# A change to a kernel

A Trainium2 kernel in Tile for eight cores. Each change is traced through the code before it is run; then its result is given, and at the end why.

## The inputs

From the reference program:

~~~python
kernel_name = 'mk_conv_seq_d1_conv_nhwc256_a1ae2d'
~~~

The reference program's inputs, by name, type and shape, before any split over the cores:

~~~text
x: bfloat16 [8, 80, 80, 256]
L0_conv_decay_h: bfloat16 [8, 80, 80]
L0_conv_decay_w: bfloat16 [8, 80, 80]
L0_conv_qkv_w: bfloat16 [256, 768]
L0_conv_qkv_b: bfloat16 [768]
L0_conv_proj_w: bfloat16 [256, 256]
L0_conv_proj_b: bfloat16 [256]
L0_conv_ln1_g: bfloat16 [256]
L0_conv_ln1_b: bfloat16 [256]
L0_conv_ln2_g: bfloat16 [256]
L0_conv_ln2_b: bfloat16 [256]
L0_conv_ffn_w1: bfloat16 [256, 512]
L0_conv_ffn_b1: bfloat16 [512]
L0_conv_ffn_w2: bfloat16 [512, 256]
L0_conv_ffn_b2: bfloat16 [256]
L0_conv_gamma: bfloat16 [256]
~~~

## The kernel

This version passes the check below.

~~~python
from contextlib import ExitStack
import concourse.bass as bass
import concourse.tile as tile
from concourse import mybir
from concourse.libnrt import PhysicalAddress
from concourse.replica_groups import get_cc_xor_peer_info
BF = mybir.dt.bfloat16
F32 = mybir.dt.float32
ALU = mybir.AluOpType
ACTF = mybir.ActivationFunctionType
ENG = mybir.EngineType
H = 80
C = 256
NH = 8
NG = 10
GR = 8
GT = GR * H
NT = GT // 128
EPS = 1e-5
NS = 3
ND = 7 - NS
def input_shard_spec():
    return {"x": (("core_a", "core_b", "hbm"), None, None, None)}
def kernel(tc, ins, outs):
    nc = tc.nc
    x = ins["x"]
    out = outs[0]
    p_ = lambda k: ins["L0_conv_" + k]
    xscr = nc.dram_tensor("xscr", [NG, GT, C], BF)
    vscr = nc.dram_tensor("vscr", [H * H, C], BF)
    recv = [nc.dram_tensor(f"recv{g}", [1 + ND, GT, C], BF) for g in range(NG)]
    own = [nc.dram_tensor(f"own{g}", [GT, C], BF) for g in range(NG)]
    with (
        tc.tile_pool(name="const", bufs=1) as cp,
        tc.tile_pool(name="big", bufs=1) as bp,
        ExitStack() as es,
    ):
        xp = es.enter_context(tc.tile_pool(name="xin", bufs=8))
        xs = {}
        def load_x(g):
            xs[g] = xp.tile([128, NT, C], BF, name="xin")
            nc.sync.dma_start(out=xs[g][:], in_=x[0, g * GR:(g + 1) * GR, :, :].flatten()
                              .rearrange("(j p c) -> p j c", p=128, c=C))
        for g in range(4):
            load_x(g)
        st_cm = tc.tile_pool(name="setup", bufs=1)
        st0 = st_cm.__enter__()
        ps_cm = tc.psum_pool(name="psetup", bufs=2)
        pmm = ps_cm.__enter__()
        ident = cp.tile([128, 128], BF, name="ident")
        idf = st0.tile([128, 128], F32, name="idf")
        nc.gpsimd.memset(idf[:], 1.0)
        nc.gpsimd.affine_select(
            out=idf[:], in_=idf[:], pattern=[[-1, 128]], compare_op=ALU.is_equal,
            fill=0.0, base=0, channel_multiplier=1,
        )
        nc.gpsimd.tensor_copy(ident[:], idf[:])
        wqr = st0.tile([128, 2, 768], BF, name="wqr")
        nc.sync.dma_start(out=wqr[:], in_=p_("qkv_w")[:, :].rearrange("(k p) n -> p k n", p=128))
        vecs = {}
        for nm in ("ln1_g", "ln1_b", "ln2_g", "ln2_b"):
            t = cp.tile([128, 2], BF, name=nm)
            nc.scalar.dma_start(out=t[:], in_=p_(nm)[:].rearrange("(k p) -> p k", p=128))
            vecs[nm] = t
        wpr = st0.tile([128, 2, C], BF, name="wpr")
        nc.sync.dma_start(out=wpr[:], in_=p_("proj_w")[:, :].rearrange("(k p) n -> p k n", p=128))
        w1r = st0.tile([128, 2, 512], BF, name="w1r")
        nc.sync.dma_start(out=w1r[:], in_=p_("ffn_w1")[:, :].rearrange("(k p) n -> p k n", p=128))
        w2 = cp.tile([128, 4, C], BF, name="w2")
        nc.sync.dma_start(out=w2[:], in_=p_("ffn_w2")[:, :].rearrange("(k p) n -> p k n", p=128))
        qkb_in = cp.tile([128, 4], BF, name="qkb_in")
        nc.scalar.dma_start(out=qkb_in[:], in_=p_("qkv_b")[0:512].rearrange("(k p) -> p k", p=128))
        b1_in = cp.tile([128, 4], BF, name="b1_in")
        nc.scalar.dma_start(out=b1_in[:], in_=p_("ffn_b1")[:].rearrange("(k p) -> p k", p=128))
        def bcast(nm, pool, src):
            t = pool.tile([128, C], BF, name=nm)
            nc.scalar.dma_start(out=t[:], in_=src.partition_broadcast(128))
            return t
        vb_in = bcast("vb_in", st0, p_("qkv_b")[512:768])
        pb_in = bcast("pb_in", st0, p_("proj_b")[:])
        gam = bcast("gam", st0, p_("gamma")[:])
        b2 = bcast("b2", cp, p_("ffn_b2")[:])
        wq = cp.tile([128, 2, 768], BF, name="wq")
        w1 = cp.tile([128, 2, 512], BF, name="w1")
        wpj = cp.tile([128, 2, C], BF, name="wpj")
        pb = cp.tile([128, C], BF, name="pb")
        g32 = cp.tile([128, 4], F32, name="g32")
        nc.vector.tensor_copy(g32[:, 0:2], vecs["ln1_g"][:])
        nc.vector.tensor_copy(g32[:, 2:4], vecs["ln2_g"][:])
        for k in range(2):
            nc.vector.tensor_scalar(wq[:, k, :], wqr[:, k, :], g32[:, k:k + 1], None, ALU.mult)
            nc.vector.tensor_scalar(w1[:, k, :], w1r[:, k, :], g32[:, 2 + k:3 + k], None, ALU.mult)
            nc.vector.scalar_tensor_tensor(wpj[:, k, :], wpr[:, k, :], 0.5, gam[:], ALU.mult, ALU.mult)
        nc.vector.tensor_tensor(pb[:], pb_in[:], gam[:], ALU.mult)
        bb = st0.tile([128, 2, 128], BF, name="bb")
        nc.vector.tensor_copy(bb[:], vecs["ln1_b"][:].unsqueeze(2).to_broadcast([128, 2, 128]))
        qkb = cp.tile([128, 4], F32, name="qkb")
        b1 = cp.tile([128, 4], F32, name="b1")
        vb = cp.tile([128, C], F32, name="vb")
        pt = pmm.tile([128, 2, 512], F32, name="pt", tag="mm")
        for m in range(4):
            for k in range(2):
                nc.tensor.matmul(pt[:, 0, m:m + 1], lhsT=wqr[:, k, m * 128:(m + 1) * 128],
                                 rhs=vecs["ln1_b"][:, k:k + 1], start=(k == 0), stop=(k == 1))
        for m in range(4):
            for k in range(2):
                nc.tensor.matmul(pt[:, 1, m:m + 1], lhsT=w1r[:, k, m * 128:(m + 1) * 128],
                                 rhs=vecs["ln2_b"][:, k:k + 1], start=(k == 0), stop=(k == 1))
        nc.vector.tensor_tensor(qkb[:], pt[:, 0, 0:4], qkb_in[:], ALU.add)
        nc.vector.tensor_tensor(b1[:], pt[:, 1, 0:4], b1_in[:], ALU.add)
        pt2 = pmm.tile([128, 2, 512], F32, name="pt2", tag="mm")
        for k in range(2):
            nc.tensor.matmul(pt2[:, 0, 0:C], lhsT=bb[:, k, :], rhs=wqr[:, k, 512:768],
                             start=(k == 0), stop=(k == 1))
        nc.vector.tensor_tensor(vb[:], pt2[:, 0, 0:C], vb_in[:], ALU.add)
        dM, dR = {}, {}
        for nm in ("decay_w", "decay_h"):
            draw = st0.tile([H, NH, H], BF, name=nm + "_raw")
            nc.sync.dma_start(out=draw[:], in_=p_(nm)[:, :, :].rearrange("n h k -> h n k"))
            d = cp.tile([128, 4, H], BF, name=nm + "_M")
            d16 = cp.tile([128, H], BF, name=nm + "_R")
            pd = pmm.tile([128, NH, 128], BF, name="pd", tag="mm")
            for n in range(NH):
                hb = 64 * (n // 4)
                nc.tensor.transpose(pd[hb:hb + 64, n % 4, 0:H], draw[:, n, 0:64], ident[:H, :H],
                                    tile_position=(0, hb))
            dr16 = st0.tile([H, NH, 16], BF, name=nm + "_r16")
            nc.vector.tensor_copy(dr16[:], draw[:, :, 64:80])
            nc.tensor.transpose(pd[:, 4, 0:H], dr16[:].rearrange("q n k -> q (n k)"), ident[:H, :H])
            nc.vector.tensor_copy(d[:], pd[:, 0:4, 0:H])
            nc.vector.tensor_copy(d16[:], pd[:, 4, 0:H])
            dM[nm], dR[nm] = d, d16
        nh = cp.tile([128, NT], F32, name="nh")
        nc.gpsimd.memset(nh[:], -0.5)
        st_cm.__exit__(None, None, None)
        ps_cm.__exit__(None, None, None)
        wp = es.enter_context(tc.tile_pool(name="work", bufs=2))
        sp = es.enter_context(tc.tile_pool(name="small", bufs=3))
        psc = es.enter_context(tc.psum_pool(name="psc", bufs=2))
        pmm = es.enter_context(tc.psum_pool(name="pmm", bufs=4))
        nh = cp.tile([128, NT], F32, name="nh")
        nc.gpsimd.memset(nh[:], -0.5)
        qT = bp.tile([128, 2, H * H], BF, name="qT")
        kT = bp.tile([128, 2, H * H], BF, name="kT")
        oTr = bp.tile([128, 2, H * H], BF, name="oTr")
        NV = 2
        slots = [cp.tile([H, NS, GR * C], BF, name=f"slot{i}") for i in range(2)]
        k16s = [cp.tile([128, 2 * 1088], BF, name=f"k16_{i}") for i in range(2)]
        v16s = [cp.tile([128, 2 * GR, C], BF, name=f"v16_{i}") for i in range(NV)]
        for t in k16s:
            nc.gpsimd.memset(t[:].bitcast(F32), 0.0)
        for t in v16s:
            nc.gpsimd.memset(t[:].rearrange("p a b -> p (a b)").bitcast(F32), 0.0)
        class Stats:
            def __init__(self, src):
                self.src = src
                self.st = sp.tile([128, NT, 6], F32, name="st")
                self.mv = sp.tile([128, NT, 2], F32, name="mv")
            def stats(self, js):
                for j in js:
                    nc.vector.bn_stats(self.st[:, j, :], self.src[:, j, :])
            def finish(self):
                mv = self.mv
                for j in range(NT):
                    nc.vector.bn_aggr(mv[:, j, :], self.st[:, j, :])
                rs = sp.tile([128, NT], F32, name="rs")
                nm = sp.tile([128, NT], F32, name="nm")
                nc.gpsimd.tensor_scalar(rs[:], mv[:, :, 1], EPS, None, ALU.add)
                nc.gpsimd.tensor_tensor(rs[:], rs[:], nh[:], ALU.pow)
                nc.gpsimd.tensor_tensor(nm[:], mv[:, :, 0], rs[:], ALU.mult)
                nc.gpsimd.tensor_scalar(nm[:], nm[:], -1.0, None, ALU.mult)
                return Norm((self.src, rs, nm))
        def ln_all(src):
            t = Stats(src)
            t.stats(range(NT))
            n = t.finish()
            n(range(NT), False)
            return n.z
        class Norm:
            def __init__(self, stats):
                self.src, self.rs, self.nm = stats
                self.z = wp.tile([128, NT, C], BF, name="z")
            def __call__(self, js, act):
                for j in js:
                    if act:
                        nc.scalar.activation(self.z[:, j, :], self.src[:, j, :], ACTF.Identity,
                                             bias=self.nm[:, j:j + 1], scale=self.rs[:, j:j + 1])
                    else:
                        nc.vector.tensor_scalar(self.z[:, j, :], self.src[:, j, :], self.rs[:, j:j + 1],
                                                self.nm[:, j:j + 1], ALU.mult, ALU.add)
        def transposes(z):
            zT = wp.tile([128, 2, GT], BF, name="zT")
            for k in range(2):
                pz = pmm.tile([128, 1024], BF, name="pz", tag="mm")
                for j in range(NT):
                    nc.tensor.transpose(pz[:, j * 128:(j + 1) * 128], z[:, j, k * 128:(k + 1) * 128], ident[:])
                nc.scalar.copy(zT[:, k, :], pz[:, 0:GT])
            return zT
        def chan_major(w, zT, chunks, emit):
            for m, i in chunks:
                ps = pmm.tile([128, 512], F32, name="ps", tag="mm")
                for k in range(2):
                    nc.tensor.matmul(ps[:, 0:320], lhsT=w[:, k, m * 128:(m + 1) * 128],
                                     rhs=zT[:, k, i * 320:(i + 1) * 320], start=(k == 0), stop=(k == 1))
                emit(m, i, ps[:, 0:320])
        TJ = ((0, 2), (2, 2), (4, 1))
        def tok_major(lhs, nk, rhs, chunks, emit):
            for j0, nj in chunks:
                ps = pmm.tile([128, 2, C], F32, name="psv", tag="mm")
                for j in range(nj):
                    for k in range(nk):
                        nc.tensor.matmul(ps[:, j, :], lhsT=lhs[:, k, (j0 + j) * 128:(j0 + j + 1) * 128],
                                         rhs=rhs(k), start=(k == 0), stop=(k == nk - 1))
                emit(j0, nj, ps[:, 0:nj, :])
        def build_k16(t, src):
            v = t[:].rearrange("p (h q) -> p h q", h=2)[:, :, 0:1024].rearrange("p h (s c) -> p h s c", c=128)
            for r in range(4):
                nc.gpsimd.tensor_copy(v[32 * r:32 * r + 32, :, :, 16 * r:16 * r + 16], src[32 * r:32 * r + 32])
        def load_v(vg):
            vm = wp.tile([128, GR, 128], BF, name="vm", bufs=3)
            for half in range(2):
                nc.sync.dma_start(out=vm[64 * half:64 * half + 64], in_=vg[0:64, :, half * 128:half * 128 + 128])
            return vm
        def load_v16(v16, vg, ns):
            for n in range(NH):
                nc.sync.dma_start(out=v16[16 * n:16 * n + 16, 0:ns, 32 * n:32 * n + 32],
                                  in_=vg[64:80, :, 32 * n:32 * n + 32])
        def mask(dst, src, dec, via_act):
            if via_act:
                raw = wp.tile([128, 640], BF, name="raw", bufs=3)
                rv = raw[:].rearrange("p (a b) -> p a b", a=2)
                nc.scalar.copy(rv, src)
                src = rv
            return lambda: nc.vector.tensor_tensor(dst, src.rearrange("p r (s q) -> p r s q", q=H), dec, ALU.mult)
        class Att:
            def __init__(self, kmain, k16, qhalf, dm, dr, vm, v16, evac):
                self.kmain, self.k16, self.qhalf, self.dm, self.dr = kmain, k16, qhalf, dm, dr
                self.vm, self.v16, self.evac = vm, v16, evac
                self.Ps = {}
            def rem(self):
                s16 = psc.tile([128, 2, 512], F32, name="sc")
                for s in range(GR):
                    for half in range(2):
                        nc.tensor.matmul(s16[:, s // 4, (s % 4) * H:(s % 4 + 1) * H],
                                         lhsT=self.k16[:, half * 1024 + s * 128:half * 1024 + (s + 1) * 128],
                                         rhs=self.qhalf(half, s), start=(half == 0), stop=(half == 1))
                self.P16 = wp.tile([128, GR, H], BF, name="P16")
                self.m16 = mask(self.P16[:].rearrange("p (a s) q -> p a s q", a=2), s16[:, :, 0:320],
                     self.dr[:].unsqueeze(1).unsqueeze(1).to_broadcast([128, 2, 4, H]), True)
            def main(self, sub, pair, via_act=True):
                sc = psc.tile([128, 2, 512], F32, name="sc")
                for s in range(4):
                    for r2 in range(2):
                        for half in range(2):
                            r = pair * 2 + r2
                            nc.tensor.matmul(sc[64 * half:64 * half + 64, r2, s * H:(s + 1) * H],
                                             lhsT=self.kmain(half, r, sub * 4 + s),
                                             rhs=self.qhalf(half, sub * 4 + s)[32 * r:32 * r + 32],
                                             start=True, stop=True, tile_position=(32 * r, 64 * half))
                P = wp.tile([128, 2, 4, H], BF, name="P", bufs=8)
                m = mask(P[:], sc[:, :, 0:320],
                     self.dm[:, 2 * pair:2 * pair + 2, :].unsqueeze(2).to_broadcast([128, 2, 4, H]),
                     via_act)
                self.Ps[sub, pair] = P
                return m
            def av16(self, sub):
                self.av = av = [pmm.tile([128, 512], F32, name="av", tag="mm") for _ in range(2)]
                for half in range(2):
                    for s in range(4):
                        nc.tensor.matmul(av[half][:, s * H:(s + 1) * H],
                                         lhsT=self.v16[:, sub * 4 + s, half * 128:half * 128 + 128],
                                             rhs=self.P16[:, sub * 4 + s, :], start=(s == 0), stop=False,
                                             skip_group_check=True)
            def avmain(self, sub):
                av = self.av
                for s in range(4):
                    for r in range(4):
                        for half in range(2):
                            nc.tensor.matmul(av[half][32 * r:32 * r + 32, s * H:(s + 1) * H],
                                                 lhsT=self.vm[64 * half:64 * half + 64, sub * 4 + s, 32 * r:32 * r + 32],
                                                 rhs=self.Ps[sub, r // 2][64 * half:64 * half + 64, r % 2, s, :],
                                                 start=False, stop=(s == 3), tile_position=(64 * half, 32 * r),
                                                 skip_group_check=True)
                for half in range(2):
                    self.evac(sub, half, av[half][:, 0:4 * H])
        def vpart(g, zT, vsb, chunks):
            def emit_v(j0, nj, ps):
                nc.vector.tensor_tensor(vsb[:, j0:j0 + nj, :], ps,
                                        vb[:].unsqueeze(1).to_broadcast([128, nj, C]), ALU.add)
            tok_major(zT, 2, lambda k: wq[:, k, 512:768], chunks, emit_v)
        def vmove(g, vsb):
            t0 = g * GT
            nc.sync.dma_start(out=vscr[t0:t0 + GT, :].rearrange("(j p) c -> p j c", p=128), in_=vsb[:])
            vg = vscr[t0:t0 + GT, :].rearrange("(r w) c -> w r c", w=H)
            vm = load_v(vg)
            v16 = v16s[(g // 2) % 2][:, (g % 2) * GR:(g % 2 + 1) * GR, :]
            load_v16(v16, vg, GR)
            return vm, v16
        def new_x():
            return xp.tile([128, NT, C], BF, name="xin")
        QKC = [(m, i) for m in (2, 3, 0, 1) for i in range(2)]
        def qkpart(g, zT, chunks):
            t0 = g * GT
            def emit_qk(m, i, ps):
                dst = qT if m < 2 else kT
                nc.scalar.activation(dst[:, m % 2, t0 + i * 320:t0 + (i + 1) * 320], ps,
                                     ACTF.Identity, bias=qkb[:, m:m + 1])
            chan_major(wq, zT, chunks, emit_qk)
        def row_k16(g):
            t0 = g * GT
            k16 = k16s[g % 2]
            build_k16(k16, kT[:, :, t0:t0 + GT].rearrange("p h (s k) -> p h s k", k=H)[:, :, :, 64:80])
            return k16
        def row_att(g, vv, k16):
            t0 = g * GT
            def evac_row(sub, half, av):
                nc.scalar.copy(oTr[:, half, t0 + sub * 320:t0 + (sub + 1) * 320], av)
            return Att(
                lambda half, r, s: kT[32 * r:32 * r + 32, half, t0 + s * H:t0 + s * H + 64],
                k16, lambda half, s: qT[:, half, t0 + s * H:t0 + (s + 1) * H],
                dM["decay_w"], dR["decay_w"], *vv, evac_row)
        es.enter_context(tc.manual_schedule(engines={ENG.PE, ENG.Pool, ENG.SP, ENG.Activation, ENG.DVE}))
        zT = transposes(ln_all(xs[0]))
        vsb = new_x()
        vpart(0, zT, vsb, TJ)
        vv = vmove(0, vsb)
        z1 = ln_all(xs[1])
        qkpart(0, zT, QKC)
        k16 = row_k16(0)
        zT = transposes(z1)
        t = Stats(xs[2])
        t.stats(range(NT))
        nz = t.finish()
        for g in range(NG):
            at = row_att(g, vv, k16)
            n1, n2, n3 = g + 1 < NG, g + 2 < NG, g + 3 < NG
            if g + 4 < NG:
                load_x(g + 4)
            vsb = new_x() if n1 else None
            m0 = at.main(0, 0)
            m1 = at.main(0, 1)
            if n1:
                vpart(g + 1, zT, vsb, TJ[0:1])
            m0()
            if n1:
                vpart(g + 1, zT, vsb, TJ[1:2])
            m1()
            if n1:
                qkpart(g + 1, zT, QKC[0:1])
                vpart(g + 1, zT, vsb, TJ[2:3])
                vv = vmove(g + 1, vsb)
            nc.sync.dma_start(out=xscr[g, :, :].rearrange("(h w) c -> h (w c)", h=H),
                              in_=x[0, :, g * GR:(g + 1) * GR, :].rearrange("h w c -> h (w c)"))
            m2 = at.main(1, 0)
            m3 = at.main(1, 1, False)
            if n2:
                nz((0, 1), False)
            m2()
            m3()
            if n1:
                qkpart(g + 1, zT, QKC[1:4])
                k16 = row_k16(g + 1)
            if n2:
                nz((2, 3, 4), False)
            at.rem()
            if n1:
                qkpart(g + 1, zT, QKC[4:6])
            at.m16()
            if n1:
                qkpart(g + 1, zT, QKC[6:7])
            if n3:
                t = Stats(xs[g + 3])
                t.stats(range(NT))
            at.av16(0)
            at.avmain(0)
            if n1:
                qkpart(g + 1, zT, QKC[7:8])
            at.av16(1)
            at.avmain(1)
            if n2:
                zT = transposes(nz.z)
            if n3:
                nz = t.finish()
        xv = x[0, :, :, :]
        kh = kT[:].rearrange("p a (h w) -> p a w h", h=H)
        qh = qT[:].rearrange("p a (h w) -> p a w h", h=H)
        def col_dma(g):
            w0 = g * GR
            xr = xp.tile([128, NT, C], BF, name="xin")
            nc.sync.dma_start(out=xr[:], in_=xscr[g, :, :].rearrange("(j p) c -> p j c", p=128))
            vg = vscr[:, :].rearrange("(h w) c -> h w c", h=H)
            vm = load_v(vg[:, w0:w0 + GR, :])
            v16b = v16s[(g // 2 + 1) % 2]
            if g % 2 == 0:
                load_v16(v16b, vg[:, w0:w0 + 2 * GR, :], 2 * GR)
            return xr, (vm, v16b[:, (g % 2) * GR:(g % 2 + 1) * GR, :])
        def col_load(g, xr, vv):
            w0 = g * GR
            kc = wp.tile([128, 2, GR, 64], BF, name="kc")
            nc.gpsimd.tensor_copy(kc[:], kh[:, :, w0:w0 + GR, 0:64])
            k16 = k16s[g % 2]
            build_k16(k16, kh[:, :, w0:w0 + GR, 64:80])
            return xr, vv, kc, k16
        def col_bias(xr):
            for j in range(NT):
                nc.gpsimd.tensor_tensor(xr[:, j, :], xr[:, j, :], pb[:], ALU.add)
        def col_att(g, ld):
            w0 = g * GR
            xr, vv, kc, k16 = ld
            oT = wp.tile([128, 2, H, GR], BF, name="oT")
            def evac_col(sub, half, av):
                wl = sub * 4
                nc.vector.tensor_tensor(
                    oT[:, half, :, wl:wl + 4].rearrange("p h w -> p w h"),
                    av.rearrange("p (w h) -> p w h", w=4),
                    oTr[:, half, :].rearrange("p (h w) -> p w h", h=H)[:, w0 + wl:w0 + wl + 4, :],
                    ALU.add)
            at = Att(lambda half, r, s: kc[32 * r:32 * r + 32, half, s, :],
                     k16, lambda half, s: qh[:, half, w0 + s, :],
                     dM["decay_h"], dR["decay_h"], *vv, evac_col)
            return at, oT
        class Ffn:
            def __init__(self, g, xb, oT):
                self.g, self.xb, self.oT = g, xb, oT
            def proj(self, chunks):
                xb = self.xb
                oTf = self.oT[:].rearrange("p a h w -> p a (h w)")
                def emit_x2(j0, nj, ps):
                    nc.vector.tensor_tensor(xb[:, j0:j0 + nj, :], ps, xb[:, j0:j0 + nj, :], ALU.add)
                tok_major(oTf, 2, lambda k: wpj[:, k, :], chunks, emit_x2)
            def bias(self):
                nc.vector.tensor_tensor(self.xb[:], self.xb[:], b2[:].unsqueeze(1).to_broadcast([128, NT, C]),
                                        ALU.add)
            def tr(self):
                self.zT = transposes(self.nz.z)
                self.hT = wp.tile([128, 4, GT], BF, name="hT", bufs=2)
            def up(self, chunks):
                def emit_h(m, i, ps):
                    nc.scalar.activation(self.hT[:, m, i * 320:(i + 1) * 320], ps, ACTF.Gelu, bias=b1[:, m:m + 1])
                chan_major(w1, self.zT, chunks, emit_h)
            def down(self, chunks):
                w0 = self.g * GR
                xb = self.xb
                def emit_res(j0, nj, ps):
                    nc.vector.tensor_tensor(xb[:, j0:j0 + nj, :], ps, xb[:, j0:j0 + nj, :], ALU.add)
                tok_major(self.hT, 4, lambda k: w2[:, k, :], chunks, emit_res)
        def free_slot(g, cc):
            i = cc.remote_sem_update_broadcast(cc.sems[NG + g], release=[slots[g % 2][:]])
            return i.ins.remote_sem_inc()
        def exchange(g, res, cc, inc):
            w0 = g * GR
            slot = slots[g % 2]
            if inc:
                cc.wait_inc(cc.sems[NG + g], inc, block_collective=True)
            for arm in tc.SwitchCoreId([ENG.Pool, ENG.SP], n=128):
                rank = arm.logical % 8
                if rank == 0:
                    if g == 0:
                        cc.wait_entry_barrier(synchronizes=[t[:] for t in slots] + [recv[0][:, :, :]])
                    nc.sync.dma_start(out=recv[g][0, :, :].rearrange("(j p) c -> p j c", p=128), in_=res[:])
                    n_inc = sum(
                        get_cc_xor_peer_info(arm.logical + r, r, node_id_4=arm.node_id_4).peer_dma_mask.bit_count()
                        for r in range(1, 8))
                    cc.wait_inc(cc.sems[g], n_inc, acquire=[slot[:], recv[g][:, :, :]])
                    nc.sync.dma_start(
                        out=out[1 + ND:8, :, w0:w0 + GR, :].rearrange("s h w c -> h s (w c)"), in_=slot[:])
                    nc.sync.dma_start(
                        out=out[0:1 + ND, :, w0:w0 + GR, :].rearrange("s h w c -> h s (w c)"),
                        in_=recv[g][:, :, :].rearrange("s (h w) c -> h s (w c)", h=H))
                else:
                    peer = get_cc_xor_peer_info(arm.logical, rank, node_id_4=arm.node_id_4)
                    to = dict(remote_sem=cc.sems[g], pid=peer.peer_pid, routing_id=peer.peer_routing_id,
                              dma_engine_mask=peer.peer_dma_mask)
                    if rank > ND:
                        nc.sync.dma_start(out=own[g][:, :].rearrange("(j p) c -> p j c", p=128), in_=res[:])
                        cc.remote_dma(slot[:, rank - 1 - ND, :], own[g][:, :].rearrange("(h w) c -> h (w c)", h=H), **to)
                    else:
                        cc.remote_dma(recv[g][rank, :, :].rearrange("(j p) c -> p j c", p=128), res[:], **to)
        UP = [(m, i) for m in range(4) for i in range(2)]
        with tc.collective(replica_groups=[list(range(8))], shared_outs=[t[:] for t in slots] + [r_[:, :, :] for r_ in recv], sems=2 * NG) as cc:
            dm = {0: col_dma(0), 1: col_dma(1)}
            ld = {0: col_load(0, *dm[0])}
            F = {}
            for i in range(NG + 3):
                at = p = f = d = None
                if i + 2 < NG:
                    dm[i + 2] = col_dma(i + 2)
                if i < NG:
                    at, oT = col_att(i, ld[i])
                    F[i] = Ffn(i, ld[i][0], oT)
                p, f, d = F.get(i - 1), F.get(i - 2), F.get(i - 3)
                if i + 1 < NG:
                    ld[i + 1] = col_load(i + 1, *dm[i + 1])
                if at:
                    m0 = at.main(0, 0)
                    m1 = at.main(0, 1)
                if f:
                    f.nz((2, 3, 4), True)
                if d:
                    d.down(TJ[0:1])
                if at:
                    m0()
                if p:
                    p.proj(TJ[0:1])
                if at:
                    m1()
                if p:
                    p.proj(TJ[1:2])
                    p.proj(TJ[2:3])
                    t = Stats(p.xb)
                    t.stats((0, 1, 2))
                if f:
                    f.tr()
                if at:
                    m2 = at.main(1, 0)
                    m3 = at.main(1, 1)
                    m2()
                if p:
                    t.stats((3, 4))
                    p.nz = t.finish()
                if at:
                    m3()
                if f:
                    f.bias()
                if d:
                    d.down(TJ[1:2])
                if f:
                    f.up(UP[0:3])
                if at:
                    at.rem()
                if f:
                    f.up(UP[3:5])
                if at:
                    at.m16()
                if d:
                    d.down(TJ[2:3])
                if f:
                    f.up(UP[5:6])
                if at:
                    col_bias(ld[i][0])
                    at.av16(0)
                    at.avmain(0)
                if f:
                    f.up(UP[6:8])
                if p:
                    p.nz((0, 1), True)
                if at:
                    at.av16(1)
                    at.avmain(1)
                if d:
                    exchange(i - 3, d.xb, cc, free_slot(i - 3, cc) if i >= 5 else 0)
~~~

## The check

Each version is built for the chip and then run in the instruction-level simulator with its race detector on. The run must end, and the outputs must be finite and agree with the reference within bounds. A version can fail by a data race, a semaphore race, a deadlock, NaN or inf, wrong values, a read of memory that it has not written, or a refusal by the build. The simulator fills memory that was never written with NaN and refuses most reads of bytes that still belong to an earlier tile. Tile gives a tile its slot at its first write; tiles of one tag take their slots in the order in which the code first writes them, while other ready work may be reordered; a deadlock over slots is found when the kernel is built.

## Change 1, to the kernel above

~~~diff
--- before.py
+++ after.py
@@ -17,7 +17,7 @@
 GT = GR * H
 NT = GT // 128
 EPS = 1e-5
-NS = 3
+NS = 5
 ND = 7 - NS
 def input_shard_spec():
     return {"x": (("core_a", "core_b", "hbm"), None, None, None)}
@@ -26,10 +26,8 @@
     x = ins["x"]
     out = outs[0]
     p_ = lambda k: ins["L0_conv_" + k]
-    xscr = nc.dram_tensor("xscr", [NG, GT, C], BF)
     vscr = nc.dram_tensor("vscr", [H * H, C], BF)
-    recv = [nc.dram_tensor(f"recv{g}", [1 + ND, GT, C], BF) for g in range(NG)]
-    own = [nc.dram_tensor(f"own{g}", [GT, C], BF) for g in range(NG)]
+    recv = [nc.dram_tensor(f"recv{g}", [ND, GT, C], BF) for g in range(NG)]
     with (
         tc.tile_pool(name="const", bufs=1) as cp,
         tc.tile_pool(name="big", bufs=1) as bp,
@@ -39,8 +37,9 @@
         xs = {}
         def load_x(g):
             xs[g] = xp.tile([128, NT, C], BF, name="xin")
-            nc.sync.dma_start(out=xs[g][:], in_=x[0, g * GR:(g + 1) * GR, :, :].flatten()
-                              .rearrange("(j p c) -> p j c", p=128, c=C))
+            src = x[0, :, g * GR:(g + 1) * GR, :].rearrange("(a j) w c -> j w a c", j=NT)
+            for j in range(NT):
+                nc.sync.dma_start(out=xs[g][:, j, :], in_=src[j])
         for g in range(4):
             load_x(g)
         st_cm = tc.tile_pool(name="setup", bufs=1)
@@ -59,7 +58,7 @@
         nc.sync.dma_start(out=wqr[:], in_=p_("qkv_w")[:, :].rearrange("(k p) n -> p k n", p=128))
         vecs = {}
         for nm in ("ln1_g", "ln1_b", "ln2_g", "ln2_b"):
-            t = cp.tile([128, 2], BF, name=nm)
+            t = st0.tile([128, 2], BF, name=nm)
             nc.scalar.dma_start(out=t[:], in_=p_(nm)[:].rearrange("(k p) -> p k", p=128))
             vecs[nm] = t
         wpr = st0.tile([128, 2, C], BF, name="wpr")
@@ -68,9 +67,9 @@
         nc.sync.dma_start(out=w1r[:], in_=p_("ffn_w1")[:, :].rearrange("(k p) n -> p k n", p=128))
         w2 = cp.tile([128, 4, C], BF, name="w2")
         nc.sync.dma_start(out=w2[:], in_=p_("ffn_w2")[:, :].rearrange("(k p) n -> p k n", p=128))
-        qkb_in = cp.tile([128, 4], BF, name="qkb_in")
+        qkb_in = st0.tile([128, 4], BF, name="qkb_in")
         nc.scalar.dma_start(out=qkb_in[:], in_=p_("qkv_b")[0:512].rearrange("(k p) -> p k", p=128))
-        b1_in = cp.tile([128, 4], BF, name="b1_in")
+        b1_in = st0.tile([128, 4], BF, name="b1_in")
         nc.scalar.dma_start(out=b1_in[:], in_=p_("ffn_b1")[:].rearrange("(k p) -> p k", p=128))
         def bcast(nm, pool, src):
             t = pool.tile([128, C], BF, name=nm)
@@ -84,7 +83,7 @@
         w1 = cp.tile([128, 2, 512], BF, name="w1")
         wpj = cp.tile([128, 2, C], BF, name="wpj")
         pb = cp.tile([128, C], BF, name="pb")
-        g32 = cp.tile([128, 4], F32, name="g32")
+        g32 = st0.tile([128, 4], F32, name="g32")
         nc.vector.tensor_copy(g32[:, 0:2], vecs["ln1_g"][:])
         nc.vector.tensor_copy(g32[:, 2:4], vecs["ln2_g"][:])
         for k in range(2):
@@ -96,7 +95,7 @@
         nc.vector.tensor_copy(bb[:], vecs["ln1_b"][:].unsqueeze(2).to_broadcast([128, 2, 128]))
         qkb = cp.tile([128, 4], F32, name="qkb")
         b1 = cp.tile([128, 4], F32, name="b1")
-        vb = cp.tile([128, C], F32, name="vb")
+        vb = cp.tile([128, C], BF, name="vb")
         pt = pmm.tile([128, 2, 512], F32, name="pt", tag="mm")
         for m in range(4):
             for k in range(2):
@@ -130,12 +129,10 @@
             nc.vector.tensor_copy(d[:], pd[:, 0:4, 0:H])
             nc.vector.tensor_copy(d16[:], pd[:, 4, 0:H])
             dM[nm], dR[nm] = d, d16
-        nh = cp.tile([128, NT], F32, name="nh")
-        nc.gpsimd.memset(nh[:], -0.5)
         st_cm.__exit__(None, None, None)
         ps_cm.__exit__(None, None, None)
         wp = es.enter_context(tc.tile_pool(name="work", bufs=2))
-        sp = es.enter_context(tc.tile_pool(name="small", bufs=3))
+        sp = es.enter_context(tc.tile_pool(name="small", bufs=2))
         psc = es.enter_context(tc.psum_pool(name="psc", bufs=2))
         pmm = es.enter_context(tc.psum_pool(name="pmm", bufs=4))
         nh = cp.tile([128, NT], F32, name="nh")
@@ -144,7 +141,7 @@
         kT = bp.tile([128, 2, H * H], BF, name="kT")
         oTr = bp.tile([128, 2, H * H], BF, name="oTr")
         NV = 2
-        slots = [cp.tile([H, NS, GR * C], BF, name=f"slot{i}") for i in range(2)]
+        slots = [cp.tile([128, NS, NT * C], BF, name=f"slot{i}") for i in range(2)]
         k16s = [cp.tile([128, 2 * 1088], BF, name=f"k16_{i}") for i in range(2)]
         v16s = [cp.tile([128, 2 * GR, C], BF, name=f"v16_{i}") for i in range(NV)]
         for t in k16s:
@@ -188,13 +185,17 @@
                     else:
                         nc.vector.tensor_scalar(self.z[:, j, :], self.src[:, j, :], self.rs[:, j:j + 1],
                                                 self.nm[:, j:j + 1], ALU.mult, ALU.add)
-        def transposes(z):
+        def transposes(z, natural=False):
             zT = wp.tile([128, 2, GT], BF, name="zT")
             for k in range(2):
                 pz = pmm.tile([128, 1024], BF, name="pz", tag="mm")
                 for j in range(NT):
                     nc.tensor.transpose(pz[:, j * 128:(j + 1) * 128], z[:, j, k * 128:(k + 1) * 128], ident[:])
-                nc.scalar.copy(zT[:, k, :], pz[:, 0:GT])
+                if natural:
+                    nc.scalar.copy(zT[:, k, :].rearrange("c (p j) -> c j p", j=NT),
+                                   pz[:, 0:GT].rearrange("c (j p) -> c j p", p=128))
+                else:
+                    nc.scalar.copy(zT[:, k, :], pz[:, 0:GT])
             return zT
         def chan_major(w, zT, chunks, emit):
             for m, i in chunks:
@@ -204,12 +205,16 @@
                                      rhs=zT[:, k, i * 320:(i + 1) * 320], start=(k == 0), stop=(k == 1))
                 emit(m, i, ps[:, 0:320])
         TJ = ((0, 2), (2, 2), (4, 1))
-        def tok_major(lhs, nk, rhs, chunks, emit):
+        def tok_major(lhs, nk, rhs, chunks, emit, natural=False):
+            def toks(k, j):
+                if natural:
+                    return lhs[:, k, :].rearrange("c (p j) -> c j p", j=NT)[:, j, :]
+                return lhs[:, k, j * 128:(j + 1) * 128]
             for j0, nj in chunks:
                 ps = pmm.tile([128, 2, C], F32, name="psv", tag="mm")
                 for j in range(nj):
                     for k in range(nk):
-                        nc.tensor.matmul(ps[:, j, :], lhsT=lhs[:, k, (j0 + j) * 128:(j0 + j + 1) * 128],
+                        nc.tensor.matmul(ps[:, j, :], lhsT=toks(k, j0 + j),
                                          rhs=rhs(k), start=(k == 0), stop=(k == nk - 1))
                 emit(j0, nj, ps[:, 0:nj, :])
         def build_k16(t, src):
@@ -287,10 +292,10 @@
             def emit_v(j0, nj, ps):
                 nc.vector.tensor_tensor(vsb[:, j0:j0 + nj, :], ps,
                                         vb[:].unsqueeze(1).to_broadcast([128, nj, C]), ALU.add)
-            tok_major(zT, 2, lambda k: wq[:, k, 512:768], chunks, emit_v)
+            tok_major(zT, 2, lambda k: wq[:, k, 512:768], chunks, emit_v, True)
         def vmove(g, vsb):
             t0 = g * GT
-            nc.sync.dma_start(out=vscr[t0:t0 + GT, :].rearrange("(j p) c -> p j c", p=128), in_=vsb[:])
+            nc.sync.dma_start(out=vscr[t0:t0 + GT, :].rearrange("(p j) c -> p j c", p=128), in_=vsb[:])
             vg = vscr[t0:t0 + GT, :].rearrange("(r w) c -> w r c", w=H)
             vm = load_v(vg)
             v16 = v16s[(g // 2) % 2][:, (g % 2) * GR:(g % 2 + 1) * GR, :]
@@ -318,16 +323,16 @@
             return Att(
                 lambda half, r, s: kT[32 * r:32 * r + 32, half, t0 + s * H:t0 + s * H + 64],
                 k16, lambda half, s: qT[:, half, t0 + s * H:t0 + (s + 1) * H],
-                dM["decay_w"], dR["decay_w"], *vv, evac_row)
+                dM["decay_h"], dR["decay_h"], *vv, evac_row)
         es.enter_context(tc.manual_schedule(engines={ENG.PE, ENG.Pool, ENG.SP, ENG.Activation, ENG.DVE}))
-        zT = transposes(ln_all(xs[0]))
+        zT = transposes(ln_all(xs[0]), True)
         vsb = new_x()
         vpart(0, zT, vsb, TJ)
         vv = vmove(0, vsb)
         z1 = ln_all(xs[1])
         qkpart(0, zT, QKC)
         k16 = row_k16(0)
-        zT = transposes(z1)
+        zT = transposes(z1, True)
         t = Stats(xs[2])
         t.stats(range(NT))
         nz = t.finish()
@@ -349,8 +354,6 @@
                 qkpart(g + 1, zT, QKC[0:1])
                 vpart(g + 1, zT, vsb, TJ[2:3])
                 vv = vmove(g + 1, vsb)
-            nc.sync.dma_start(out=xscr[g, :, :].rearrange("(h w) c -> h (w c)", h=H),
-                              in_=x[0, :, g * GR:(g + 1) * GR, :].rearrange("h w c -> h (w c)"))
             m2 = at.main(1, 0)
             m3 = at.main(1, 1, False)
             if n2:
@@ -378,7 +381,7 @@
             at.av16(1)
             at.avmain(1)
             if n2:
-                zT = transposes(nz.z)
+                zT = transposes(nz.z, True)
             if n3:
                 nz = t.finish()
         xv = x[0, :, :, :]
@@ -387,7 +390,8 @@
         def col_dma(g):
             w0 = g * GR
             xr = xp.tile([128, NT, C], BF, name="xin")
-            nc.sync.dma_start(out=xr[:], in_=xscr[g, :, :].rearrange("(j p) c -> p j c", p=128))
+            nc.sync.dma_start(out=xr[:], in_=x[0, w0:w0 + GR, :, :].flatten()
+                              .rearrange("(p j c) -> p j c", p=128, c=C))
             vg = vscr[:, :].rearrange("(h w) c -> h w c", h=H)
             vm = load_v(vg[:, w0:w0 + GR, :])
             v16b = v16s[(g // 2 + 1) % 2]
@@ -407,27 +411,27 @@
         def col_att(g, ld):
             w0 = g * GR
             xr, vv, kc, k16 = ld
-            oT = wp.tile([128, 2, H, GR], BF, name="oT")
+            oT = wp.tile([128, 2, GR, H], BF, name="oT")
             def evac_col(sub, half, av):
                 wl = sub * 4
                 nc.vector.tensor_tensor(
-                    oT[:, half, :, wl:wl + 4].rearrange("p h w -> p w h"),
+                    oT[:, half, wl:wl + 4, :],
                     av.rearrange("p (w h) -> p w h", w=4),
                     oTr[:, half, :].rearrange("p (h w) -> p w h", h=H)[:, w0 + wl:w0 + wl + 4, :],
                     ALU.add)
             at = Att(lambda half, r, s: kc[32 * r:32 * r + 32, half, s, :],
                      k16, lambda half, s: qh[:, half, w0 + s, :],
-                     dM["decay_h"], dR["decay_h"], *vv, evac_col)
+                     dM["decay_w"], dR["decay_w"], *vv, evac_col)
             return at, oT
         class Ffn:
             def __init__(self, g, xb, oT):
                 self.g, self.xb, self.oT = g, xb, oT
             def proj(self, chunks):
                 xb = self.xb
-                oTf = self.oT[:].rearrange("p a h w -> p a (h w)")
+                oTf = self.oT[:].rearrange("p a w h -> p a (w h)")
                 def emit_x2(j0, nj, ps):
                     nc.vector.tensor_tensor(xb[:, j0:j0 + nj, :], ps, xb[:, j0:j0 + nj, :], ALU.add)
-                tok_major(oTf, 2, lambda k: wpj[:, k, :], chunks, emit_x2)
+                tok_major(oTf, 2, lambda k: wpj[:, k, :], chunks, emit_x2, True)
             def bias(self):
                 nc.vector.tensor_tensor(self.xb[:], self.xb[:], b2[:].unsqueeze(1).to_broadcast([128, NT, C]),
                                         ALU.add)
@@ -447,9 +451,10 @@
         def free_slot(g, cc):
             i = cc.remote_sem_update_broadcast(cc.sems[NG + g], release=[slots[g % 2][:]])
             return i.ins.remote_sem_inc()
-        def exchange(g, res, cc, inc):
-            w0 = g * GR
-            slot = slots[g % 2]
+        def group_out(lo, hi, g):
+            return out[lo:hi, g * GR:(g + 1) * GR, :, :].rearrange("s h w c -> s (h w c)").rearrange(
+                "s (p f) -> p s f", p=128)
+        def send(g, res, cc, inc):
             if inc:
                 cc.wait_inc(cc.sems[NG + g], inc, block_collective=True)
             for arm in tc.SwitchCoreId([ENG.Pool, ENG.SP], n=128):
@@ -457,34 +462,39 @@
                 if rank == 0:
                     if g == 0:
                         cc.wait_entry_barrier(synchronizes=[t[:] for t in slots] + [recv[0][:, :, :]])
-                    nc.sync.dma_start(out=recv[g][0, :, :].rearrange("(j p) c -> p j c", p=128), in_=res[:])
-                    n_inc = sum(
-                        get_cc_xor_peer_info(arm.logical + r, r, node_id_4=arm.node_id_4).peer_dma_mask.bit_count()
-                        for r in range(1, 8))
-                    cc.wait_inc(cc.sems[g], n_inc, acquire=[slot[:], recv[g][:, :, :]])
-                    nc.sync.dma_start(
-                        out=out[1 + ND:8, :, w0:w0 + GR, :].rearrange("s h w c -> h s (w c)"), in_=slot[:])
-                    nc.sync.dma_start(
-                        out=out[0:1 + ND, :, w0:w0 + GR, :].rearrange("s h w c -> h s (w c)"),
-                        in_=recv[g][:, :, :].rearrange("s (h w) c -> h s (w c)", h=H))
+                    nc.sync.dma_start(out=group_out(0, 1, g), in_=res[:].rearrange("p j c -> p (j c)").unsqueeze(1))
                 else:
                     peer = get_cc_xor_peer_info(arm.logical, rank, node_id_4=arm.node_id_4)
                     to = dict(remote_sem=cc.sems[g], pid=peer.peer_pid, routing_id=peer.peer_routing_id,
                               dma_engine_mask=peer.peer_dma_mask)
                     if rank > ND:
-                        nc.sync.dma_start(out=own[g][:, :].rearrange("(j p) c -> p j c", p=128), in_=res[:])
-                        cc.remote_dma(slot[:, rank - 1 - ND, :], own[g][:, :].rearrange("(h w) c -> h (w c)", h=H), **to)
+                        cc.remote_dma(slots[g % 2][:, rank - 1 - ND, :], res[:].rearrange("p j c -> p (j c)"), **to)
                     else:
-                        cc.remote_dma(recv[g][rank, :, :].rearrange("(j p) c -> p j c", p=128), res[:], **to)
+                        cc.remote_dma(recv[g][rank - 1, :, :].rearrange("(p j) c -> p (j c)", p=128),
+                                      res[:].rearrange("p j c -> p (j c)"), **to)
+        def collect(g, cc):
+            slot = slots[g % 2]
+            for arm in tc.SwitchCoreId([ENG.Pool, ENG.SP], n=128):
+                if arm.logical % 8 == 0:
+                    n_inc = sum(
+                        get_cc_xor_peer_info(arm.logical + r, r, node_id_4=arm.node_id_4).peer_dma_mask.bit_count()
+                        for r in range(1, 8))
+                    cc.wait_inc(cc.sems[g], n_inc, acquire=[slot[:], recv[g][:, :, :]])
+                    nc.sync.dma_start(out=group_out(1 + ND, 8, g), in_=slot[:])
+                    nc.sync.dma_start(out=group_out(1, 1 + ND, g),
+                                      in_=recv[g][:, :, :].rearrange("s (p j) c -> p s (j c)", p=128))
         UP = [(m, i) for m in range(4) for i in range(2)]
         with tc.collective(replica_groups=[list(range(8))], shared_outs=[t[:] for t in slots] + [r_[:, :, :] for r_ in recv], sems=2 * NG) as cc:
             dm = {0: col_dma(0), 1: col_dma(1)}
             ld = {0: col_load(0, *dm[0])}
             F = {}
+            pend = []
             for i in range(NG + 3):
                 at = p = f = d = None
                 if i + 2 < NG:
                     dm[i + 2] = col_dma(i + 2)
+                while pend:
+                    collect(pend.pop(0), cc)
                 if i < NG:
                     at, oT = col_att(i, ld[i])
                     F[i] = Ffn(i, ld[i][0], oT)
@@ -548,4 +558,8 @@
                     at.av16(1)
                     at.avmain(1)
                 if d:
-                    exchange(i - 3, d.xb, cc, free_slot(i - 3, cc) if i >= 5 else 0)
+                    send(i - 3, d.xb, cc, free_slot(i - 3, cc) if i >= 5 else 0)
+                    pend.append(i - 3)
+                    if i + 2 >= NG:
+                        while pend:
+                            collect(pend.pop(0), cc)
~~~

### Trace

**Step 1. The diff, in order.**
- NS 3→5, so ND is 2.
- `xscr` and `own` are removed; `recv[g]` becomes `[2, 640, 256]`.
- `load_x` reads a column group by five DMAs, one per j.
- `vecs`, `qkb_in`, `b1_in` and `g32` move from `cp` to `st0`; `vb` becomes bf16; the first `nh` goes; `small` has 2 bufs.
- `slots` become `[128, 5, 1280]`.
- `transposes` and `tok_major` gain `natural`; `vpart` and `proj` use it; `vmove` writes `(p j)`.
- `decay_w` and `decay_h` swap; the `xscr` copy leaves the row loop; `col_dma` reads `x`.
- `oT` becomes `[128, 2, GR, H]`.
- `exchange` splits into `send` and `collect`, with a `pend` list.

**Step 2. SBUF space, in bytes per partition.** `big`: 3 × 25600 = 76800. `xin`: 8 × 2560 = 20480. `work`: z 5120, zT 5120, vm 6144, raw 3840, P16 2560, P 10240, kc 4096, oT 5120, hT 10240, together 52480. `small` per buffer: st 128, mv 64, rs 32, nm 32 = 256, so 512. `const`: ident 256, w2 2048, b2 512, wq 3072, w1 2048, wpj 1024, pb 512, qkb 32, b1 32, vb 512, decay 1280 + 320, nh 32, slots 25600, k16 8704, v16 16384 = 62368. The total is 212640. The Trainium skill's SBUF page gives about 208 KiB usable, 212992. The fit leaves 352 bytes. The slots cost 1024 more, and the moves, `vb` and `small` pay nearly all of it back.

**Step 3. Are the moved setup tiles read after `st_cm.__exit__`?** `vecs` feeds `g32`, `bb` and the `pt` matmuls; `qkb_in` and `b1_in` feed the two adds into `qkb` and `b1`; `g32` feeds the weight scaling. All stand above the exit. `nh` is still written by the second memset before the first `Stats.finish`.

**Step 4. `load_x`.** `x[0, :, 8g:8g+8, :]` is `[80, 8, 256]`. With h = 5a + j, `src[j]` is `[8, 16, 256]`, while `xs[g][:, j, :]` is `[128, 256]`. Both hold 32768 elements, walked as w, a, c against p, c, so p = 16w + a. The (w, a) strides are 256 and 102400 elements, which do not merge, so the two patterns have different ranks. Whether the builder accepts equal counts with unequal shapes is not printed; every other DMA here has equal shapes. This stays an open risk. The five pieces cover all 128 × 5 × 256 elements, so nothing stays unwritten.

**Step 5. Token order, row phase.** Partition p, block j holds w = p // 16 and h = 5(p % 16) + j. Then 80w + h = 5p + j. For p = 0, j = 0 it is token 0; p = 17, j = 2 gives w = 1, h = 7, token 87 = 5·17 + 2; p = 127, j = 4 gives 639. `zT[:, k, :].rearrange("c (p j) -> c j p", j=NT)` receives `pz` at j·128 + p and puts it at 5p + j. So zT, and with it qT and kT, is ordered w-major within the group. `toks` picks columns 5p + j, giving `vsb[p, j]` for that token, and `vmove` writes row 5p + j of `vscr`. The stationary step of 5 lies along the free dimension and K stays on partitions, as a matmul operand needs.

**Step 6. Do the attention phases still mean the same?** The first phase now attends over h for each w, with `decay_h`. In the second, `kh = kT ... "p a (h w) -> p a w h"` has the real w as its outer index, so `kh[:, :, w0 + s, :]` is image row w0 + s over all w, with `decay_w`. `vscr` read as `"(h w) c -> h w c"` gives keys w by image row. The results are only added (`oT = av + oTr`), so the order of the phases does not matter. `oTr` is addressed through the same transposed view.

**Step 7. Residual and FFN.** `xr` reads image rows 8g to 8g+7 contiguously as (p j c), token 5p + j = 80·(row) + w. `oT` flattened as (w h) has the same index, and `proj` passes True. `tr` and `down` stay on j·128 + p at both ends, which returns to block j, partition p of `xb`. Mixing the two layouts would be wrong values, but each pair agrees. `col_dma` no longer needs `xscr`; `x` is an input, so no writer is missing.

**Step 8. Output mapping.** `group_out` takes eight contiguous rows, 163840 = 128 × 1280 elements, as p, s, f. `res` with `unsqueeze(1)` is `[128, 1, 1280]` against `[128, 1, 1280]`. Ranks 1, 2 go to `recv` 0, 1 and outputs 1, 2; ranks 3 to 7 go to slot rows 0 to 4 and outputs 3 to 7. Every acquired byte is written by some rank. `recv` is written and read by `(p j)`. The SBUF-to-slot send has equal `[128, 1280]` shapes, and `res` needs no bounce through `own` now that slot partitions equal its own.

**Step 9. Semaphores and slot reuse.** One remote DMA per rank still raises `cc.sems[g]`, so `n_inc` holds. The deferral by hand: i=3 send(0); i=4 collect(0), send(1); i=5 collect(1), free_slot(2), send(2); i=7 collect(3), send(4); i=8 collect(4), send(5), collect(5); i=12 send(9), collect(9), `pend` empty. Could free_slot(g) precede the read of slot g−2? For g=2, collect(0) was issued in the iteration before; for g=7 at i=10, collect(5) was at i=8. The `release=[slots[g % 2][:]]` names the tile those output DMAs read, so the release follows their completion.

**Step 10. Can collect wait in a circle?** Rank 0 at collect(g) needs the peers' send(g), which needs every core's free_slot(g). Rank 0 issues its own free_slot(g) ahead of send(g), hence ahead of collect(g). Peers have no lines of their own in collect. At i=5, `col_dma(7)` precedes collect(1) on the SP queue and needs the xin slot eight allocations back, whose readers were issued earlier. No cycle forms.

**Step 11. `small` with 2 bufs.** The row loop's `nz` uses its rs and nm before the next `t.finish()`. In the column loop, rs of iteration i is last read by `f.nz((2, 3, 4), True)` at the head of i+1; `finish` in i+1 takes the other buffer and i+2 reuses the first. st and mv end at `finish`. Two suffice.

**Step 12. Remaining operands.** bf16 `vb` adds one rounding to a value stored as bf16 anyway. The zT copy reads PSUM bf16 on ScalarE and writes SBUF, which the Trainium skill's PSUM page allows. `evac_col` keeps one PSUM input.

**Step 13. Weighing.** No certain fault was found. The riskiest new access is the `[8, 16, 256]` source into `[128, 256]`; equal element order and count close its values, but builder acceptance is not shown. Slot reuse after the deferred collect is closed by `release=[slots[g % 2][:]]`. The forecast is a pass, with a build refusal next.

Verdict before the run: it passes the check (chance of passing: 77 in 100).

### Result

The version passed the check.

## Why change 1 passed

A near version was refused by the build:

~~~text
ValueError: Not enough space for pool "work" with 51.25 kb per partition, max_allocated=0 in MemoryType.SB. There was 51.21875 kb per partition left
Pool allocated at kernel.py:155
~~~

From that version to this one:

~~~diff
--- before.py
+++ after.py
@@ -59,5 +59,5 @@
         vecs = {}
         for nm in ("ln1_g", "ln1_b", "ln2_g", "ln2_b"):
-            t = cp.tile([128, 2], BF, name=nm)
+            t = st0.tile([128, 2], BF, name=nm)
             nc.scalar.dma_start(out=t[:], in_=p_(nm)[:].rearrange("(k p) -> p k", p=128))
             vecs[nm] = t
@@ -68,7 +68,7 @@
         w2 = cp.tile([128, 4, C], BF, name="w2")
         nc.sync.dma_start(out=w2[:], in_=p_("ffn_w2")[:, :].rearrange("(k p) n -> p k n", p=128))
-        qkb_in = cp.tile([128, 4], BF, name="qkb_in")
+        qkb_in = st0.tile([128, 4], BF, name="qkb_in")
         nc.scalar.dma_start(out=qkb_in[:], in_=p_("qkv_b")[0:512].rearrange("(k p) -> p k", p=128))
-        b1_in = cp.tile([128, 4], BF, name="b1_in")
+        b1_in = st0.tile([128, 4], BF, name="b1_in")
         nc.scalar.dma_start(out=b1_in[:], in_=p_("ffn_b1")[:].rearrange("(k p) -> p k", p=128))
         def bcast(nm, pool, src):
@@ -84,5 +84,5 @@
         wpj = cp.tile([128, 2, C], BF, name="wpj")
         pb = cp.tile([128, C], BF, name="pb")
-        g32 = cp.tile([128, 4], F32, name="g32")
+        g32 = st0.tile([128, 4], F32, name="g32")
         nc.vector.tensor_copy(g32[:, 0:2], vecs["ln1_g"][:])
         nc.vector.tensor_copy(g32[:, 2:4], vecs["ln2_g"][:])
@@ -96,5 +96,5 @@
         qkb = cp.tile([128, 4], F32, name="qkb")
         b1 = cp.tile([128, 4], F32, name="b1")
-        vb = cp.tile([128, C], F32, name="vb")
+        vb = cp.tile([128, C], BF, name="vb")
         pt = pmm.tile([128, 2, 512], F32, name="pt", tag="mm")
         for m in range(4):
@@ -130,10 +130,8 @@
             nc.vector.tensor_copy(d16[:], pd[:, 4, 0:H])
             dM[nm], dR[nm] = d, d16
-        nh = cp.tile([128, NT], F32, name="nh")
-        nc.gpsimd.memset(nh[:], -0.5)
         st_cm.__exit__(None, None, None)
         ps_cm.__exit__(None, None, None)
         wp = es.enter_context(tc.tile_pool(name="work", bufs=2))
-        sp = es.enter_context(tc.tile_pool(name="small", bufs=3))
+        sp = es.enter_context(tc.tile_pool(name="small", bufs=2))
         psc = es.enter_context(tc.psum_pool(name="psc", bufs=2))
         pmm = es.enter_context(tc.psum_pool(name="pmm", bufs=4))
~~~

The version holds because its SBUF budget just closes. The two slots at `[128, NS, NT * C]` and NS = 5 take 25600 bytes per partition, 1024 more than before. The near version still had `vecs`, `qkb_in`, `b1_in` and `g32` in `cp` and `vb` in F32. The message says pool "work" needs 51.25 kb, which is 52480 bytes, and found 51.21875 kb, 52448 bytes: 32 short.

`t = st0.tile([128, 2], BF, name=nm)` and its companions move seven small tiles into the setup pool, which is closed before "work" opens. At 32 bytes padded each that frees 224; `vb = cp.tile([128, C], BF, name="vb")` frees 512. Removing the first `nh` frees 32 more only if the two `nh` tiles did not share a slot. After "work" 704 or 736 bytes remain. "small" needs 256 per buffer, so 3 buffers (768) would likely not fit, while `bufs=2` (512) does.

The rule, that all open pools must fit a partition, comes from the message. Values hold because each (p j) layout is paired: `vmove` with `vpart`, `col_dma` with `proj` and `group_out`. Slot reuse is ordered by `release=[slots[g % 2][:]]`.

On a chip. No chip run of this version is shown, and a pass in the simulator leaves that open.

The trace in hindsight. The forecast was right. Step 2 decided it: its 52480 for "work" equals the message's 51.25 kb, and the savings it names without adding them, 224 for the moves, 512 for `vb` and 256 for `small`, come to 992 against the slots' 1024.

Step 2 is false at "The fit leaves 352 bytes". It used the page's approximate 208 KiB. The near run's 52448 left, with 160384 or 160416 bytes in the earlier pools, puts the space at 212832 or 212864, so likely 192 or 224 remain.

The other steps recount correctly. Step 4 left builder acceptance of `[8, 16, 256]` into `[128, 256]` as an open guess; the pass settles it, and settles the space doubt too. No second fault was named.

To carry over. When a change enlarges persistent tiles in a nearly full SBUF, add every open pool in padded bytes in the order the pools open. Treat the page's "about 208 KiB" as approximate and check that each tile moved to a setup pool is last read before that pool closes.
